# Causal latent attention block with post-layer-norms and an fp8-rounded linear layer

A Trainium2 kernel in raw Bass, and a series of changes to it. Each change is traced through the code, then its result is given.

The kernel computes causal attention for 2048 rows and 16 heads of width 8, then a residual with layer norm, a linear layer on fp8-rounded activations and a second residual with layer norm. The scalar and vector engines split the projected q and k into three bf16 parts, which go through DRAM into `q_aug` and `k_aug`, so that one matmul sums all nine part products. Heads run three to a `Fori` trip: PE interleaves score tiles, value groups and the coming heads' max tiles, the scalar engine exponentiates into the ring `probs`, gpsimd masks diagonal blocks and the vector engine reduces the maxima. Hand-written semaphores give all the order between engines; the per-head ones exist in three copies, and `sync` clears the previous head's copy in each step that has `more` set.

## The inputs

The reference program's inputs, by name, type and shape:

~~~text
L0_attn_hidden_states: float32 [1, 2048, 128]
L0_attn_Wq: float32 [128, 128]
L0_attn_Wk_down: float32 [64, 128]
L0_attn_Wv_down: float32 [64, 128]
L0_attn_q_to_latent: float32 [16, 8, 64]
L0_attn_v_up: float32 [16, 64, 8]
L0_attn_Wout: float32 [128, 128]
L0_ffn_weight: float32 [128, 128]
L0_ffn_bias: float32 [128]
~~~

## The kernel

This version passes the check below. Parts that the changes do not touch are left out, as marked.

~~~python
import concourse.bass as bass
from concourse import mybir
from contextlib import ExitStack
def postln_block_kernel(nc, x, xT, wqT, wk_down, wv_down, q2lT, v_upT, woutT, ffn_wT, ffn_bias, out):
    f32, bf16, f16 = mybir.dt.float32, mybir.dt.bfloat16, mybir.dt.float16
    fp8 = mybir.dt.float8e4
    ALU, ACT, AX = mybir.AluOpType, mybir.ActivationFunctionType, mybir.AxisListType
    T, E = x.shape
    L = wk_down.shape[0]
    H = 16
    D = E // H
    BT = 128
    NB = T // BT
    CW = 512
    NC = T // CW
    BC = CW // BT
    PARTS = 3
    ROWS = PARTS * PARTS * D
    PAD = 96
    AUG = 128
    VW = 32
    HW = D + 1
    SCALE = 1.0 / 8.0
    EPS = 1e-5
    assert L == 64 and ROWS == 72
    S_TILES = [(i, c, min(CW, (i + 1) * BT - c * CW)) for i in range(NB) for c in range(i // BC + 1)]
    NS = len(S_TILES)
    DIAGONALS = [u for u, (i, c, w) in enumerate(S_TILES) if c == i // BC]
    GROUPS = [[j] for j in range(2 * BC)] + [[8, 9], [10, 11], [12, 13, 14, 15]]
    NG = len(GROUPS)
    def tiles_of(js):
        out = []
        for n, j in enumerate(js):
            c0 = j // BC
            for c in range(c0, NC):
                o = (j - BC * c0) * BT if c == c0 else 0
                out.append((j, c, o, (n * (NC - c0) + c - c0) * CW))
        return out
    TILES = [tiles_of(js) for js in GROUPS]
    FIRST = [sum(len(t) for t in TILES[:n]) for n in range(NG + 1)]
    NT = FIRST[NG]
    LAST_TILES, LAST_ENDS = [], []
    for c in range(NC):
        for j0 in range(0, BC * (c + 1), BC):
            LAST_TILES.append([(j, c, max(j - BC * c, 0) * BT, (j - j0) * CW) for j in range(j0, j0 + BC)])
        LAST_ENDS.append(len(LAST_TILES))
    LAST_NG = len(LAST_TILES)
    LAST_FIRST = [BC * n for n in range(LAST_NG + 1)]
    def layout(last):
        return (LAST_TILES, LAST_FIRST) if last else (TILES, FIRST)
    UNROLL = 3
    S_RING, T_RING, P_RING = 3, 3, 3
    EARLY = 20
    assert NS == NT and H % UNROLL == 1 and sorted(sum(GROUPS, [])) == list(range(NB))
    with ExitStack() as ctx:
        def sb(name, shape, dt=f32):
            return ctx.enter_context(nc.sbuf_tensor(name, shape, dt))
        def sem(name):
            return ctx.enter_context(nc.semaphore(name))
        x_sb = sb("x_sb", [BT, NB, E])
        xT_sb = sb("xT_sb", [E, T])
        wqT_sb = sb("wqT_sb", [E, E])
        wk_sb = sb("wk_sb", [L, E])
        wv_sb = sb("wv_sb", [L, E])
        q2l_sb = sb("q2l_sb", [L, E])
        vup_sb = sb("vup_sb", [L, E])
        wout_sb = sb("wout_sb", [E, E])
        wf_sb = sb("wf_sb", [E, E])
        bias_sb = sb("bias_sb", [BT, E])
        wkh_sb = sb("wkh_sb", [E, E])
        wvh_sb = sb("wvh_sb", [E, E])
        rest = sb("rest", [E, 2, CW])
        q_parts = sb("q_parts", [E, PARTS, T], bf16)
        k_parts = sb("k_parts", [E, PARTS, T], bf16)
# ... lines 75 to 77 left out
        v_head = sb("v_head", [BT, UNROLL, NB, VW])
        probs = sb("probs", [BT, P_RING, T])
        ctx_sb = sb("ctx_sb", [BT, CW])
        heads = sb("heads", [BT, NB, E])
# ... lines 82 to 109 left out
        s_bank = [ctx.enter_context(nc.psum_tensor(f"s_bank{n}", [BT, CW], f32)) for n in range(S_RING)]
        t_bank = [ctx.enter_context(nc.psum_tensor(f"t_bank{n}", [BT, CW], f32)) for n in range(T_RING)]
        o_bank = ctx.enter_context(nc.psum_tensor("o_bank", [BT, CW], f32))
        misc = ctx.enter_context(nc.psum_tensor("misc", [BT, CW], f32))
        turned = misc[:, 0:NB * UNROLL * HW].rearrange("p (b r) -> p b r", r=UNROLL * HW)
        max_t = misc[0:PARTS * NB, CW - BT // 2:].bitcast(bf16)
        q_dram = nc.dram_tensor("q_parts_dram", [E, PARTS, T], bf16, kind="Internal").ap()
        k_dram = nc.dram_tensor("k_parts_dram", [E, PARTS, T], bf16, kind="Internal").ap()
# ... lines 118 to 137 left out
        def head_sems(name):
            return [sem(f"{name}{b}") for b in range(UNROLL)]
# ... lines 140 to 156 left out
        HEAD_SEMS = [cleared, qk_loaded, max_loaded, s_ready, s_reduced, max_ready, max_split, max_turned, max_copied,
# ... lines 158 to 167 left out
        z_stats = sem("z_stats")
        z_moments = sem("z_moments")
        z_dev = sem("z_dev")
        z_inverted = sem("z_inverted")
        z_shift = sem("z_shift")
        y_ready = sem("y_ready")
        y_rounded = sem("y_rounded")
        yb_ready = sem("yb_ready")
        y_biased = sem("y_biased")
        y_turned = sem("y_turned")
        y_copied = sem("y_copied")
        ffn_ready = sem("ffn_ready")
        ffn_rounded = sem("ffn_rounded")
        r_ready = sem("r_ready")
        r_stats = sem("r_stats")
        r_moments = sem("r_moments")
        r_dev = sem("r_dev")
        r_inverted = sem("r_inverted")
        r_shift = sem("r_shift")
        out_ready = sem("out_ready")
        last_out_ready = sem("last_out_ready")
        weights_ready = sem("weights_ready")
        root_steps = sem("root_steps")
        stored = sem("stored")
        CONSTANTS, PRESETS = 11 + UNROLL, 2
        LOOPS = (H - 2) // UNROLL
        QK_LOADS, MAX_LOADS = 16 * (PARTS + 1), 16
        SPLIT_AFTER, TURN_MAX_AFTER = 7, 9
        block = ctx.enter_context(nc.Block())
        banks = t_bank + [o_bank]
        chunk_bank = s_bank + [o_bank]
        LAST = (H - 1) % UNROLL
        WEIGHT_STEPS = 9
        @block.sync
        def _(sp):
            def load_xT(c):
                cs = slice(c * CW, (c + 1) * CW)
                sp.dma_start(xT_sb[:, cs], xT[:, cs]).then_inc(xT_loaded[c], 16)
            sp.dma_start(wqT_sb[:], wqT).then_inc(q_weights_loaded, 16)
            load_xT(0)
            sp.dma_start(wk_sb[:], wk_down).then_inc(k_weights_loaded, 16)
# ... lines 209 to 213 left out
            def store_parts(n):
                c, is_k = n // 2, n % 2
                cs = slice(c * CW, (c + 1) * CW)
                dst, src, done = (k_dram, k_parts, k_stored) if is_k else (q_dram, q_parts, q_stored)
                sp.wait_ge(third_part, n + 1)
                sp.dma_start(dst[:, :, cs], src[:, :, cs]).then_inc(done[c], 16)
            def load_head(h, b, cs, done):
                width, size = cs.stop - cs.start, PARTS * D
                k_rows = k_dram[bass.ds(h * D, D), :, cs].rearrange("d j t -> (d j) t").rearrange("(o r) t -> o r t", o=1)
                sp.dma_start(k_aug[0:ROWS, b, cs], k_rows.broadcast_to([PARTS, size, width])).then_inc(done, 16)
                for i in range(PARTS):
                    q_rows = q_dram[bass.ds(h * D, D), i:i + 1, cs]
                    sp.dma_start(q_aug[i * size:(i + 1) * size, b, cs],
                                 q_rows.broadcast_to([D, PARTS, width])).then_inc(done, 16)
            def load_chunk(c):
                sp.wait_ge(q_stored[c], 16)
                sp.wait_ge(k_stored[c], 16)
                load_head(0, 0, slice(c * CW, (c + 1) * CW), chunk_loaded[c])
            def load_max(b):
                sp.wait_ge(max_copied[b], 1)
                sp.dma_start(q_aug[PAD:PAD + PARTS, b, :], max_rows[:]).then_inc(max_loaded[b], 16)
# ... lines 235 to 246 left out
            def step(h, b, more):
                nxt, old = (b + 1) % UNROLL, (b + 2) % UNROLL
                if more:
                    sp.wait_ge(t_exped[b], FIRST[2] + 1)
                    sp.wait_ge(p_used[b], 2)
                    sp.wait_ge(v_ready[nxt], 1)
                    for sems in HEAD_SEMS:
                        sp.sem_clear(sems[old])
                    sp.sem_inc(cleared[b], 1)
                    load_head(h + 2, old, slice(0, T), qk_loaded[old])
                load_max(nxt)
# ... lines 258 to 272 left out
        def _(pool):
# ... lines 274 to 286 left out
            pool.wait_ge(constants, 6)
            pool.memset(eps[:], EPS).then_inc(constants, 1)
            pool.wait_ge(constants, 7)
            pool.memset(q_aug[64:128, 1:UNROLL, :].bitcast(f32), 0.0).then_inc(constants, 1)
# ... lines 291 to 305 left out
            def copy_values(h, b):
                pool.tensor_copy(v_head[:, b, :, b * HW:b * HW + D], v_all[:, :, bass.ds(h * D, D)]).then_inc(v_ready[b], 1)
            def split_max(b, first=False):
                done = max_split[b]
                pool.wait_ge(max_ready[b], 1)
                if not first:
                    pool.wait_ge(max_turned[(b + 2) % UNROLL], 1)
                pool.tensor_copy(max_parts[:, 0, :], neg_max[:]).then_inc(done, 1)
                pool.wait_ge(done, 1)
                pool.tensor_tensor(max_rest[:], neg_max[:], max_parts[:, 0, :], ALU.subtract).then_inc(done, 1)
                pool.wait_ge(done, 2)
                pool.tensor_copy(max_parts[:, 1, :], max_rest[:]).then_inc(done, 1)
                pool.wait_ge(done, 3)
                pool.tensor_tensor(max_parts[:, 2, :], max_rest[:], max_parts[:, 1, :], ALU.subtract).then_inc(done, 1)
            def mask_group(b, n, last=False):
                tiles, start = layout(last)
                for k, (j, c, o, col) in enumerate(tiles[n]):
                    if c == j // BC:
                        pool.wait_ge(t_exped[b], start[n] + k + 1)
                        d = probs[:, (b * NG + n) % P_RING, col + o:col + o + BT]
                        pool.affine_select(out=d, in_=d, compare_op=ALU.is_ge, fill=0.0, base=0,
                                           pattern=[[1, BT]], channel_multiplier=-1).then_inc(masked[b], 1)
            pool.wait_ge(values_copied, NC)
            copy_values(0, 0)
            split_max(0, first=True)
            mask_group(0, 0)
            mask_group(0, 1)
            def step(h, b, last_next=False):
                nxt, old = (b + 1) % UNROLL, (b + 2) % UNROLL
                pool.wait_ge(p_used[old], NG)
                copy_values(h + 1, nxt)
                for n in range(2, NG):
                    mask_group(b, n)
                    if n == SPLIT_AFTER:
                        split_max(nxt)
                mask_group(nxt, 0, last_next)
                mask_group(nxt, 1, last_next)
            with pool.Fori(0, LOOPS) as it:
                for k in range(UNROLL):
                    step(it * UNROLL + k, k)
            for h in range(LOOPS * UNROLL, H - 1):
                step(h, h % UNROLL, h + 2 == H)
            steps = [0]
            def root_step(ins):
                ins.then_inc(root_steps, 1)
                steps[0] += 1
                pool.wait_ge(root_steps, steps[0])
            def invert_deviation(c):
                cs = slice(c * BC, (c + 1) * BC)
                v, a, g = root[:, 0, :], root[:, 1, :], rstd[:, 0, cs]
                pool.wait_ge(z_moments, c + 1)
                root_step(pool.tensor_scalar(v, mv[:, 0, cs, 1], EPS, None, ALU.add))
                root_step(pool.tensor_scalar(g.bitcast(mybir.dt.int32), v.bitcast(mybir.dt.int32), -0.5,
                                             float(0x5F3759DF), ALU.mult, ALU.add))
                for k in range(3):
                    root_step(pool.tensor_tensor(a, g, g, ALU.mult))
                    root_step(pool.tensor_tensor(a, a, v, ALU.mult))
                    root_step(pool.tensor_scalar(a, a, -0.5, 1.5, ALU.mult, ALU.add))
                    ins = pool.tensor_tensor(g, g, a, ALU.mult)
                    if k < 2:
                        root_step(ins)
                ins.then_inc(z_inverted, 1)
            for n in range(2, LAST_NG):
                mask_group(LAST, n, True)
                if n == LAST_ENDS[2] - 1:
                    invert_deviation(0)
            for c in range(NC):
                pool.wait_ge(y_ready, c + 1)
                pool.wait_ge(y_rounded, c + 1)
                for t in range(c * BC, (c + 1) * BC):
                    ins = pool.tensor_tensor(y[:, t, :], y[:, t, :], bias_sb[:], ALU.add)
                ins.then_inc(y_biased, 1)
        @block.scalar
        def _(act):
            def part(n, p):
                c = n // 2
                return (k_parts if n % 2 else q_parts)[:, p, c * CW:(c + 1) * CW]
            for n in range(2 * NC + 1):
                if n < 2 * NC:
                    act.wait_ge(projected, n + 1)
                    act.activation(part(n, 0), banks[n % 4][:], ACT.Copy).then_inc(first_part, 1)
                if n == 0:
                    act.wait_ge(k_folded, 1)
                    act.activation(wkh_sb[:], misc[:, 0:E], ACT.Copy, scale=SCALE).then_inc(k_folded_sb, 1)
                if n >= 1:
                    act.wait_ge(rest_ready, n)
                    act.activation(part(n - 1, 1), rest[:, (n - 1) % 2, :], ACT.Copy).then_inc(second_part, 1)
            act.wait_ge(v_folded, 1)
            act.activation(wvh_sb[:], misc[:, E:2 * E], ACT.Copy).then_inc(v_folded_sb, 1)
            for c in range(NC):
                act.wait_ge(projected, 2 * NC + c + 1)
                act.activation(v_all[:, c * BC:(c + 1) * BC, :].rearrange("p b e -> p (b e)"),
                               banks[c][:], ACT.Copy).then_inc(values_copied, 1)
            def exp_group(b, n, first=False, last=False):
                if n >= P_RING:
                    act.wait_ge(p_used[b], n - P_RING + 1)
                elif not first:
                    act.wait_ge(p_used[(b + 2) % UNROLL], NG + n - P_RING + 1)
                tiles, start = layout(last)
                for k, (j, c, o, col) in enumerate(tiles[n]):
                    u = start[n] + k
                    act.wait_ge(t_ready[b], u + 1)
                    act.activation(probs[:, (b * NG + n) % P_RING, col + o:col + CW],
                                   t_bank[(b * NT + u) % T_RING][:, o:CW], ACT.Exp).then_inc(t_exped[b], 1)
            def copy_max(b, first=False):
                if not first:
                    act.wait_ge(max_loaded[(b + 2) % UNROLL], MAX_LOADS)
                act.wait_ge(max_turned[b], 1)
                act.activation(max_rows[:], max_t, ACT.Copy).then_inc(max_copied[b], 1)
            def copy_sums(b):
                act.wait_ge(p_used[b], NG)
                act.activation(ctx_sb[:], o_bank[:], ACT.Copy).then_inc(o_copied[b], 1)
            copy_max(0, first=True)
            exp_group(0, 0, first=True)
            exp_group(0, 1, first=True)
            def step(b, last_next=False):
                nxt = (b + 1) % UNROLL
                for n in range(2, NG):
                    exp_group(b, n)
                    if n == TURN_MAX_AFTER:
                        copy_max(nxt)
                exp_group(nxt, 0, last=last_next)
                if b == UNROLL - 1:
                    copy_sums(b)
                exp_group(nxt, 1, last=last_next)
            with act.Fori(0, LOOPS) as it:
                for k in range(UNROLL):
                    step(k)
            for h in range(LOOPS * UNROLL, H - 1):
                step(h % UNROLL, h + 2 == H)
            for n in range(1, LAST_NG):
                if n >= 2:
                    exp_group(LAST, n, last=True)
                if n in LAST_ENDS:
                    c = LAST_ENDS.index(n)
                    act.wait_ge(p_used[LAST], n)
                    act.activation(ctx_sb[:, c * BT:(c + 1) * BT], chunk_bank[c][:, 0:BT],
                                   ACT.Copy).then_inc(sums_copied, 1)
            def deviation(c, which, moments, done):
                cs = slice(c * BC, (c + 1) * BC)
                act.wait_ge(moments, c + 1)
                act.activation(dev[:, which, cs], mv[:, which, cs, 1], ACT.Sqrt, bias=eps[:]).then_inc(done, 1)
            def copy_heads(c):
                act.wait_ge(heads_turned, c + 1)
                act.activation(heads_t[:, c, :], chunk_bank[c][:], ACT.Copy).then_inc(heads_copied, 1)
            def copy_y(c):
                act.wait_ge(y_turned, c + 1)
                act.activation(y_t[:, c, :], chunk_bank[c][:, 0:CW // 2].bitcast(bf16), ACT.Copy).then_inc(y_copied, 1)
            def round_ffn(c):
                act.wait_ge(ffn_ready, c + 1)
                act.activation(f_h[:, c * BC:(c + 1) * BC, :].rearrange("p b e -> p (b e)"), chunk_bank[c][:],
                               ACT.Copy).then_inc(ffn_rounded, 1)
            def norm(c, which, src, dst, inverted, shifted, steps, done):
                act.wait_ge(inverted, c + 1)
                act.wait_ge(shifted, steps)
                for t in range(c * BC, (c + 1) * BC):
                    ins = act.activation(dst[:, t, :], src[:, t, :], ACT.Identity, bias=shift[:, which, t:t + 1],
                                         scale=rstd[:, which, t:t + 1])
                ins.then_inc(done, 1)
            def first_norm(c):
                norm(c, 0, z, y, z_inverted, z_shift, c, y_ready)
            def second_norm(c):
                norm(c, 1, y, z, r_inverted, r_shift, c + 1, out_ready)
            def widen_y(c):
                act.wait_ge(y_rounded, c + 1)
                act.activation(y_b[:, c * BC:(c + 1) * BC, :], y8[:, c * BC:(c + 1) * BC, :],
                               ACT.Copy).then_inc(yb_ready, 1)
            deviation(1, 0, z_moments, z_dev)
            copy_y(0)
            first_norm(1)
            copy_heads(3)
            round_ffn(0)
            deviation(2, 0, z_moments, z_dev)
            widen_y(1)
            copy_y(1)
            first_norm(2)
            round_ffn(1)
            deviation(0, 1, r_moments, r_dev)
            widen_y(2)
            copy_y(2)
            deviation(3, 0, z_moments, z_dev)
            round_ffn(2)
            first_norm(3)
# ... lines 489 to 498 left out
        def _(pe):
            pe.wait_ge(q_weights_loaded, 16)
            for n in range(2 * NC):
                c, is_k = n // 2, n % 2
                if n == 1:
                    pe.wait_ge(k_weights_loaded, 32)
                    pe.matmul(misc[:, 0:E], wk_sb[:], q2l_sb[:], start=True, stop=True).then_inc(k_folded, 1)
                    pe.wait_ge(k_folded_sb, 1)
                if not is_k:
                    pe.wait_ge(xT_loaded[c], 16)
                if n >= 4:
                    pe.wait_ge(rest_ready, n - 3)
                pe.matmul(banks[n % 4][:], (wkh_sb if is_k else wqT_sb)[:], xT_sb[:, c * CW:(c + 1) * CW],
                          start=True, stop=True).then_inc(projected, 1)
            pe.wait_ge(v_weights_loaded, 32)
            pe.matmul(misc[:, E:2 * E], wv_sb[:], vup_sb[:], start=True, stop=True).then_inc(v_folded, 1)
            def project_values(i):
                c, t = i // BC, i * BT
                if i == 0:
                    pe.wait_ge(v_folded_sb, 1)
                pe.wait_ge(rest_ready, NC + c + 1)
                mm = pe.matmul(banks[c][:, t - c * CW:t - c * CW + BT], xT_sb[:, t:t + BT], wvh_sb[:],
                               start=True, stop=True)
                if i % BC == BC - 1:
                    mm.then_inc(projected, 1)
            def max_tile(b, u, first=False):
                i, c, w = S_TILES[u]
                bank = s_bank[(b * NS + u) % S_RING]
                if u >= S_RING:
                    pe.wait_ge(s_reduced[b], u - S_RING + 1)
                elif not first:
                    pe.wait_ge(s_reduced[(b + 2) % UNROLL], NS + u - S_RING + 1)
                pe.matmul(bank[:, 0:w], q_aug[0:PAD, b, i * BT:(i + 1) * BT],
                          k_aug[0:PAD, b, c * CW:c * CW + w], start=True, stop=True).then_inc(s_ready[b], 1)
            def score_tile(b, n, k, first=False, last=False):
                tiles, start = layout(last)
                j, c, o, col = tiles[n][k]
                u = start[n] + k
                if u >= T_RING:
                    pe.wait_ge(t_exped[b], u - T_RING + 1)
                elif not first:
                    pe.wait_ge(t_exped[(b + 2) % UNROLL], NT + u - T_RING + 1)
                pe.matmul(t_bank[(b * NT + u) % T_RING][:, o:CW], k_aug[:, b, j * BT:(j + 1) * BT],
                          q_aug[:, b, c * CW + o:(c + 1) * CW], start=True, stop=True).then_inc(t_ready[b], 1)
            def score_group(b, n, max_tiles, first=False, last=False):
                for k in range(len(layout(last)[0][n])):
                    score_tile(b, n, k, first, last)
                    if max_tiles:
                        max_tile(*max_tiles.pop(0))
            def value_group(b, n):
                if n == 0 and b == 0:
                    pe.wait_ge(o_copied[UNROLL - 1], 1)
                pe.wait_ge(t_exped[b], FIRST[n + 1])
                for m, j in enumerate(GROUPS[n]):
                    pe.wait_ge(masked[b], j + 1)
                    c0 = j // BC
                    cols = probs[:, (b * NG + n) % P_RING, m * (NC - c0) * CW:(m + 1) * (NC - c0) * CW]
                    cols = cols.rearrange("p (c q t) -> p c q t", q=BC, t=BT)
                    sums = o_bank[:].rearrange("p (c t) -> p c t", t=BT)
                    for q in range(BC):
                        lo = c0 if BC * c0 + q >= j else c0 + 1
                        if lo < NC:
                            mm = pe.matmul(sums[q * VW:(q + 1) * VW, lo:NC, :], v_head[:, b, j, :],
                                           cols[:, lo - c0:, q, :], start=j == 0 and b == 0,
                                           stop=lo == NC - 1 and BC * lo + q == j and b == UNROLL - 1)
                mm.then_inc(p_used[b], 1)
            def turn_sums(b):
                pe.wait_ge(o_copied[b], 1)
                for c in range(NC):
                    mm = pe.matmul(turned[:, c * BC:(c + 1) * BC, :].rearrange("p b r -> p (b r)"),
                                   ctx_sb[:, c * BT:(c + 1) * BT], sel[:].rearrange("p b r -> p (b r)"),
                                   start=True, stop=True)
                mm.then_inc(ctx_turned[b], 1)
            def turn_max(b):
                pe.wait_ge(max_split[b], 4)
                pe.transpose(max_t, max_parts[:].rearrange("p a b -> p (a b)"), ident_b[:]).then_inc(max_turned[b], 1)
            for u, (i, c, w) in enumerate(S_TILES):
                if i % BC == 0 and c == 0:
                    pe.wait_ge(chunk_loaded[i // BC], QK_LOADS)
                max_tile(0, u, first=True)
                if c == i // BC:
                    project_values(i)
            pe.wait_ge(qk_loaded[1], QK_LOADS)
            early = [(1, u) for u in range(EARLY)]
            for _ in range(6):
                max_tile(*early.pop(0))
            turn_max(0)
            while len(early) > 8:
                max_tile(*early.pop(0))
            pe.wait_ge(values_copied, NC)
            pe.wait_ge(max_loaded[0], MAX_LOADS)
            score_group(0, 0, early, first=True)
            score_group(0, 1, early, first=True)
            def step(b, more2):
                nxt, old = (b + 1) % UNROLL, (b + 2) % UNROLL
                tiles = [(nxt, u) for u in range(EARLY, NS)]
                tiles += [(old, u) for u in range(EARLY)] if more2 else []
                pe.wait_ge(v_ready[b], 1)
                for n in range(NG):
                    if n == 1 and b == 0:
                        pe.wait_ge(normalised[old], 1)
                    value_group(b, n)
                    if n + 2 < NG:
                        if n + 2 == SPLIT_AFTER and more2:
                            pe.wait_ge(cleared[b], 1)
                        if n + 2 == SPLIT_AFTER + 1 and more2:
                            pe.wait_ge(qk_loaded[old], QK_LOADS)
                        score_group(b, n + 2, tiles)
                        if n + 2 == TURN_MAX_AFTER:
                            turn_max(nxt)
                    else:
                        if n + 2 == NG:
                            pe.wait_ge(max_loaded[nxt], MAX_LOADS)
                        score_group(nxt, n + 2 - NG, tiles, last=not more2)
                assert not tiles
                if b == UNROLL - 1:
                    pe.wait_ge(max_copied[nxt], 1)
                    turn_sums(b)
# ... lines 617 to 619 left out
            for h in range(LOOPS * UNROLL, H - 1):
                step(h % UNROLL, h + 2 < H)
            def last_value_part(n, part):
                if part == 0:
                    pe.wait_ge(t_exped[LAST], LAST_FIRST[n + 1])
# ... lines 625 to 635 left out
            def turn_last_sums(c):
                pe.wait_ge(sums_copied, c + 1)
                pe.matmul(chunk_bank[c][:, 0:BC * HW].rearrange("p (b r) -> p b r", r=HW),
                          ctx_sb[:, c * BT:(c + 1) * BT], sel[:, :, 0:HW], start=True, stop=True).then_inc(sums_turned, 1)
            def turn_heads(c):
                pe.wait_ge(heads_ready, c + 1)
                for b in range(BC):
                    mm = pe.transpose(chunk_bank[c][:, b * BT:(b + 1) * BT], heads[:, c * BC + b, :], ident_f[:])
                mm.then_inc(heads_turned, 1)
            def project_out(c, blocks=range(BC)):
                pe.wait_ge(heads_copied, c + 1)
                for b in blocks:
                    mm = pe.matmul(chunk_bank[c][:, b * BT:(b + 1) * BT], heads_t[:, c, b * BT:(b + 1) * BT],
                                   wout_sb[:], start=True, stop=True)
                if b == BC - 1:
                    mm.then_inc(attn_ready, 1)
            def turn_y(c):
                pe.wait_ge(yb_ready, c + 1)
                for b in range(BC):
                    mm = pe.transpose(chunk_bank[c][:, b * BT // 2:(b + 1) * BT // 2].bitcast(bf16),
                                      y_b[:, c * BC + b, :], ident_b[:])
                mm.then_inc(y_turned, 1)
            def linear(c):
                pe.wait_ge(y_copied, c + 1)
                for b in range(BC):
                    mm = pe.matmul(chunk_bank[c][:, b * BT:(b + 1) * BT], y_t[:, c, b * BT:(b + 1) * BT],
                                   w_q[:], start=True, stop=True)
                mm.then_inc(ffn_ready, 1)
            pe.wait_ge(tail_loaded, 64)
            pe.wait_ge(v_ready[LAST], 1)
            for n in range(LAST_NG):
# ... lines 667 to 670 left out
                for k in range(BC):
                    if k == BC // 2:
                        last_value_part(n, 1)
                    if n + 2 < LAST_NG:
                        score_tile(LAST, n + 2, k, last=True)
                    for c, end in enumerate(LAST_ENDS[:-1]):
                        if n == end and k == 1:
                            turn_last_sums(c)
                        if n == end + 1 and k == 1:
                            turn_heads(c)
                        if n == end + 2 and k % 2 and c < 2:
                            project_out(c, range(k - 1, k + 1))
            project_out(2)
# ... lines 684 to 688 left out
            linear(1)
            turn_y(2)
            linear(2)
            turn_y(3)
            linear(3)
        @block.vector
        def _(dve):
            last = UNROLL - 1
            dve.memset(tile_max[:], -3.0e38).then_inc(p_used[last], NG)
            dve.memset(rstd[:, 0, :], 0.0).then_inc(o_copied[last], 1)
            dve.memset(recip[:], 0.0).then_inc(normalised[last], 1)
            dve.memset(q_aug[64:128, 0, :].bitcast(f32), 0.0).then_inc(preset, 1)
            dve.memset(k_aug[64:96, 0, :].bitcast(f32), 0.0).then_inc(preset, 1)
            dve.wait_ge(constants, 2)
            dve.tensor_copy(sel[:], ident_f[:].rearrange("p (q r) -> p q r", q=BC)[:, :, 0:UNROLL * HW]).then_inc(preset, 1)
            def part(n, p):
                c = n // 2
                return (k_parts if n % 2 else q_parts)[:, p, c * CW:(c + 1) * CW]
            for n in range(2 * NC + 1):
                if n < 2 * NC:
                    dve.wait_ge(first_part, n + 1)
                    if n >= 2:
                        dve.wait_ge(third_part, n - 1)
                    dve.tensor_tensor(rest[:, n % 2, :], banks[n % 4][:], part(n, 0),
                                      ALU.subtract).then_inc(rest_ready, 1)
                if n >= 1:
                    dve.wait_ge(second_part, n)
                    dve.tensor_tensor(part(n - 1, 2), rest[:, (n - 1) % 2, :], part(n - 1, 1),
                                      ALU.subtract).then_inc(third_part, 1)
            def reduce_tile(b, u):
                i, c, w = S_TILES[u]
                dve.wait_ge(s_ready[b], u + 1)
                scores, top = s_bank[(b * NS + u) % S_RING][:, 0:w], tile_max[:, b, i, c:c + 1]
                if c == i // BC:
                    if i >= BC:
                        dve.wait_ge(s_reduced[b], DIAGONALS[i - BC] + 1)
                    ins = dve.tensor_tensor_reduce(masked_scores[:, i % BC, 0:w], scores, mask[:, CW - w:], 1.0, -3.0e38,
                                                   ALU.add, ALU.max, top)
                else:
                    ins = dve.tensor_reduce(top, scores, AX.X, ALU.max)
                ins.then_inc(s_reduced[b], 1)
            def negate_max(b):
                dve.wait_ge(s_reduced[b], NS)
                dve.tensor_reduce(neg_max[:], tile_max[:, b], AX.X, ALU.max, negate=True).then_inc(max_ready[b], 1)
            def normalise(h, b):
                sums = turned.rearrange("p b (k r) -> p b k r", r=HW)
                out_heads = heads[:].rearrange("p b (h d) -> p b h d", d=D)[:, :, bass.ds(h - (UNROLL - 1), UNROLL), :]
                dve.wait_ge(ctx_turned[b], 1)
                dve.reciprocal(recip[:], sums[:, :, :, D]).then_inc(recip_ready, 1)
                dve.wait_ge(recip_ready, 1)
                dve.sem_clear(recip_ready)
                dve.tensor_tensor(out_heads, sums[:, :, :, 0:D],
                                  recip[:].rearrange("p b (k o) -> p b k o", o=1).broadcast_to([BT, NB, UNROLL, D]),
                                  ALU.mult).then_inc(normalised[b], 1)
            dve.wait_ge(constants, 5)
            for u in range(NS):
# ... lines 745 to 748 left out
            def step(h, b, more2):
                nxt, old = (b + 1) % UNROLL, (b + 2) % UNROLL
                for u in range(EARLY, NS):
                    reduce_tile(nxt, u)
                negate_max(nxt)
                if more2:
                    for u in range(EARLY):
                        reduce_tile(old, u)
                if b == UNROLL - 1:
                    normalise(h, b)
# ... lines 759 to 763 left out
            count = [0]
            def weight_step(ins):
                ins.then_inc(weights_ready, 1)
                count[0] += 1
                dve.wait_ge(weights_ready, count[0])
# ... lines 769 to 780 left out
            def chunk(tensor, c):
                return tensor[:, c * BC:(c + 1) * BC]
            def flat(tensor, c):
                return chunk(tensor, c).rearrange("p b e -> p (b e)")
            def copy_last_sums(c):
                dve.wait_ge(p_used[LAST], LAST_ENDS[c])
                dve.tensor_copy(ctx_sb[:, c * BT:(c + 1) * BT], chunk_bank[c][:, 0:BT]).then_inc(sums_copied, 1)
            def normalise_last(c):
                sums = chunk_bank[c][:, 0:BC * HW].rearrange("p (b d) -> p b d", d=HW)
                inverse = chunk(recip, c)[:, :, 0:1]
                dve.wait_ge(sums_turned, c + 1)
                dve.reciprocal(inverse, sums[:, :, D:HW]).then_inc(sums_inverted, 1)
                dve.wait_ge(sums_inverted, c + 1)
                dve.tensor_tensor(chunk(heads, c)[:, :, E - D:], sums[:, :, 0:D],
                                  inverse.broadcast_to([BT, BC, D]), ALU.mult).then_inc(heads_ready, 1)
            def copy_heads(c):
                dve.wait_ge(heads_turned, c + 1)
                dve.tensor_copy(heads_t[:, c, :], chunk_bank[c][:]).then_inc(heads_copied, 1)
            def moments(c, which, src, stats_done, done):
                for t in range(c * BC, (c + 1) * BC):
                    dve.bn_stats(stats[:, which, t, :], src[:, t, :]).then_inc(stats_done, 1)
                for t in range(c * BC, (c + 1) * BC):
                    dve.wait_ge(stats_done, t + 1)
                    ins = dve.bn_aggr(mv[:, which, t, :], stats[:, which, t, :])
                ins.then_inc(done, 1)
            def residual(c):
                dve.wait_ge(attn_ready, c + 1)
                dve.tensor_tensor(flat(z, c), chunk_bank[c][:], flat(x_sb, c), ALU.add).then_inc(z_ready, 1)
                dve.wait_ge(z_ready, c + 1)
                moments(c, 0, z, z_stats, z_moments)
            def first_norm(c):
                dve.wait_ge(z_inverted, c + 1)
                dve.wait_ge(z_moments, c + 1)
                for t in range(c * BC, (c + 1) * BC):
                    ins = dve.tensor_scalar(y[:, t, :], z[:, t, :], mv[:, 0, t, 0:1], rstd[:, 0, t:t + 1],
                                            ALU.subtract, ALU.mult)
                ins.then_inc(y_ready, 1)
                round_y(c)
                dve.wait_ge(y_rounded, c + 1)
                dve.tensor_copy(chunk(y_b, c), chunk(y8, c)).then_inc(yb_ready, 1)
            def round_y(c):
                dve.wait_ge(y_ready, c + 1)
                dve.tensor_copy(chunk(y8, c), chunk(y, c), saturate=False).then_inc(y_rounded, 1)
            def second_residual(c):
                dve.wait_ge(y_biased, c + 1)
                dve.wait_ge(ffn_rounded, c + 1)
                dve.tensor_tensor(chunk(y, c), chunk(y, c), chunk(f_h, c), ALU.add).then_inc(r_ready, 1)
                dve.wait_ge(r_ready, c + 1)
                moments(c, 1, y, r_stats, r_moments)
            def scale_shift(c, which, moments_done, dev_ready, steps, inverted, shifted):
                rs = chunk(rstd[:, which], c)
                dve.wait_ge(dev_ready, steps)
                dve.reciprocal(rs, chunk(dev[:, which], c)).then_inc(inverted, 1)
                dve.wait_ge(inverted, c + 1)
                dve.wait_ge(moments_done, c + 1)
                dve.scalar_tensor_tensor(out=chunk(shift[:, which], c), in0=chunk(mv[:, which], c)[:, :, 0],
                                         scalar=-1.0, in1=rs, op0=ALU.mult, op1=ALU.mult).then_inc(shifted, 1)
            def last_norm(c):
                dve.wait_ge(r_dev, c + 1)
                dve.reciprocal(chunk(rstd[:, 1], c), chunk(dev[:, 1], c)).then_inc(r_inverted, 1)
                dve.wait_ge(r_inverted, c + 1)
                dve.wait_ge(r_moments, c + 1)
                for t in range(c * BC, (c + 1) * BC):
                    ins = dve.tensor_scalar(z[:, t, :], y[:, t, :], mv[:, 1, t, 0:1], rstd[:, 1, t:t + 1],
                                            ALU.subtract, ALU.mult)
                ins.then_inc(last_out_ready, 1)
            def first_scale(c):
                scale_shift(c, 0, z_moments, z_dev, c, z_inverted, z_shift)
            def second_scale(c):
                scale_shift(c, 1, r_moments, r_dev, c + 1, r_inverted, r_shift)
# ... lines 851 to 877 left out
_INS = ["x", "xT", "wqT", "wk_down", "wv_down", "q2lT", "v_upT", "woutT", "ffn_wT", "ffn_bias"]
def kernel(L0_attn_hidden_states, L0_attn_Wq, L0_attn_Wk_down, L0_attn_Wv_down, L0_attn_q_to_latent,
# ... lines 880 to 885 left out
    T, E = x.shape
    H, D, L = L0_attn_q_to_latent.shape
# ... lines 888 to 901 left out
    for name in _INS:
        a = np.ascontiguousarray(laid[name])
        arrays[f"in_{name}"] = a
        args.append(nc.dram_tensor(f"in_{name}", a.shape, _mybir.dt.from_np(a.dtype), kind="ExternalInput").ap())
    out = nc.dram_tensor("out", (T, E), _mybir.dt.from_np(x.dtype), kind="ExternalOutput").ap()
# ... lines 907 to 910 left out
~~~

## The check

Each version is built for the chip and then run in the instruction-level simulator with its race detector on. The run must end, and the outputs must be finite and agree with the reference within bounds. A version can fail by a data race (a PSUM bank conflict among them), a semaphore race, a deadlock, NaN or inf, wrong values, a read of memory that it has not written, or a refusal by the build. The simulator fills memory that was never written with NaN and refuses most reads of bytes that still belong to an earlier tile.

## Change 1, to the kernel above

~~~diff
--- before.py
+++ after.py
@@ -380,16 +380,23 @@
             def part(n, p):
                 c = n // 2
                 return (k_parts if n % 2 else q_parts)[:, p, c * CW:(c + 1) * CW]
-            for n in range(2 * NC + 1):
-                if n < 2 * NC:
-                    act.wait_ge(projected, n + 1)
-                    act.activation(part(n, 0), banks[n % 4][:], ACT.Copy).then_inc(first_part, 1)
-                if n == 0:
-                    act.wait_ge(k_folded, 1)
-                    act.activation(wkh_sb[:], misc[:, 0:E], ACT.Copy, scale=SCALE).then_inc(k_folded_sb, 1)
-                if n >= 1:
-                    act.wait_ge(rest_ready, n)
-                    act.activation(part(n - 1, 1), rest[:, (n - 1) % 2, :], ACT.Copy).then_inc(second_part, 1)
+            def take_first(n):
+                act.wait_ge(projected, n + 1)
+                act.activation(part(n, 0), banks[n % 4][:], ACT.Copy).then_inc(first_part, 1)
+            def take_second(n):
+                act.wait_ge(rest_ready, n + 1)
+                act.activation(part(n, 1), rest[:, n % 2, :], ACT.Copy).then_inc(second_part, 1)
+            take_first(0)
+            act.wait_ge(k_folded, 1)
+            act.activation(wkh_sb[:], misc[:, 0:E], ACT.Copy, scale=SCALE).then_inc(k_folded_sb, 1)
+            take_second(0)
+            take_first(1)
+            take_second(1)
+            for n in range(2, 2 * NC):
+                take_first(n)
+                if n > 2:
+                    take_second(n - 1)
+            take_second(2 * NC - 1)
             act.wait_ge(v_folded, 1)
             act.activation(wvh_sb[:], misc[:, E:2 * E], ACT.Copy).then_inc(v_folded_sb, 1)
             for c in range(NC):
~~~

On the scalar engine, the loop that makes the first and second bf16 parts becomes `take_first` and `take_second`, with parts 0 and 1 each finished before the next begins and later parts overlapped as before. Two things are to be checked: whether each `rest_ready` count that `take_second` awaits is reached without a later `first_part`, and whether `second_part` counts still name the part that `vector` reads.

The vector loop raises `rest_ready` to n+1 with part n's first subtraction. Ahead of it stand waits for `first_part` at n+1 and, from n=2, `third_part` at n-1. The scalar queue begins `take_first(0)`, `take_second(0)`, `take_first(1)`, `take_second(1)`, so the counts 1 and 2 awaited there need `first_part` 1 and 2, both already raised. For n>=2, `third_part` n-1 needs `second_part` n-1, which part n-2's `take_second` raised earlier on the same queue. PE awaits `rest_ready` at n-3 for n>=4, a count that part n-4's `take_second` has already seen. No awaited count depends on a later `take_first`.

`take_second` runs for 0 and 1, for 2 to 6 inside the loop (n=3 to 7), then for 7: eight increments in index order. The Trainium skill's PSUM page calls ScalarE's queue a strict FIFO, so a count of n means parts 0 to n-1 are written. Vector waits for `second_part` at n and reads `part(n - 1, 1)`. It rewrites `rest[:, n % 2, :]` only after `third_part` n-1, hence after both reads of part n-2.

Verdict: it passes the check.

Result: the version passed the check.

## Change 2, to the kernel above

~~~diff
--- before.py
+++ after.py
@@ -704,17 +704,22 @@
             def part(n, p):
                 c = n // 2
                 return (k_parts if n % 2 else q_parts)[:, p, c * CW:(c + 1) * CW]
-            for n in range(2 * NC + 1):
-                if n < 2 * NC:
-                    dve.wait_ge(first_part, n + 1)
-                    if n >= 2:
-                        dve.wait_ge(third_part, n - 1)
-                    dve.tensor_tensor(rest[:, n % 2, :], banks[n % 4][:], part(n, 0),
-                                      ALU.subtract).then_inc(rest_ready, 1)
-                if n >= 1:
-                    dve.wait_ge(second_part, n)
-                    dve.tensor_tensor(part(n - 1, 2), rest[:, (n - 1) % 2, :], part(n - 1, 1),
-                                      ALU.subtract).then_inc(third_part, 1)
+            def subtract_first(n):
+                dve.wait_ge(first_part, n + 1)
+                if n >= 2:
+                    dve.wait_ge(third_part, n - 1)
+                dve.tensor_tensor(rest[:, n % 2, :], banks[n % 4][:], part(n, 0), ALU.subtract).then_inc(rest_ready, 1)
+            def subtract_second(n):
+                dve.wait_ge(second_part, n + 1)
+                dve.tensor_tensor(part(n, 2), rest[:, n % 2, :], part(n, 1), ALU.subtract).then_inc(third_part, 1)
+            for n in range(2):
+                subtract_first(n)
+                subtract_second(n)
+            for n in range(2, 2 * NC):
+                subtract_first(n)
+                if n > 2:
+                    subtract_second(n - 1)
+            subtract_second(2 * NC - 1)
             def reduce_tile(b, u):
                 i, c, w = S_TILES[u]
                 dve.wait_ge(s_ready[b], u + 1)
~~~

On the vector engine, the subtraction loop becomes `subtract_first` and `subtract_second`, with parts 0 and 1 each finished before the next begins and later parts overlapped as before. Two things are to be checked: whether `second_part` can reach each count awaited by `subtract_second` while the scalar loop keeps its order, and whether `rest[:, n % 2, :]` is rewritten only after its previous contents were read.

`subtract_second(n)` awaits `second_part` at n+1. The scalar loop raises that count in its iteration n+1, behind two waits: `projected` at n+2 for the next first copy (for n<7) and `rest_ready` at n+1. The latter comes from `subtract_first(n)`, which always stands ahead of `subtract_second(n)`. For n=0, `projected` 2 needs `k_folded_sb`, raised in scalar iteration 0. From part 4 on, PE awaits `rest_ready` at three below its part index, raised by a `subtract_first` four parts back. Nothing in the scalar loop waits for `third_part`, so every count from 1 to 8 is reached.

Slot `rest[:, n % 2, :]` is next written by part n+2's `subtract_first`, which awaits `third_part` at n+1. `subtract_second(n)` raises that count on finishing its own read, and it had awaited `second_part` n+1, raised when the scalar copy had read the slot. The awaited instruction is always queued earlier: seconds 0 and 1 precede first 2, and second 2 is issued in iteration 3, before first 4. Both readers are therefore done before each rewrite.

Verdict: it passes the check.

Result: the version passed the check.

## Change 3, on top of change 1

~~~diff
--- before.py
+++ after.py
@@ -552,6 +552,8 @@
                     score_tile(b, n, k, first, last)
                     if max_tiles:
                         max_tile(*max_tiles.pop(0))
+                if len(max_tiles) > 20 and n == 4:
+                    max_tile(*max_tiles.pop(0))
             def value_group(b, n):
                 if n == 0 and b == 0:
                     pe.wait_ge(o_copied[UNROLL - 1], 1)
@@ -711,17 +713,22 @@
             def part(n, p):
                 c = n // 2
                 return (k_parts if n % 2 else q_parts)[:, p, c * CW:(c + 1) * CW]
-            for n in range(2 * NC + 1):
-                if n < 2 * NC:
-                    dve.wait_ge(first_part, n + 1)
-                    if n >= 2:
-                        dve.wait_ge(third_part, n - 1)
-                    dve.tensor_tensor(rest[:, n % 2, :], banks[n % 4][:], part(n, 0),
-                                      ALU.subtract).then_inc(rest_ready, 1)
-                if n >= 1:
-                    dve.wait_ge(second_part, n)
-                    dve.tensor_tensor(part(n - 1, 2), rest[:, (n - 1) % 2, :], part(n - 1, 1),
-                                      ALU.subtract).then_inc(third_part, 1)
+            def subtract_first(n):
+                dve.wait_ge(first_part, n + 1)
+                if n >= 2:
+                    dve.wait_ge(third_part, n - 1)
+                dve.tensor_tensor(rest[:, n % 2, :], banks[n % 4][:], part(n, 0), ALU.subtract).then_inc(rest_ready, 1)
+            def subtract_second(n):
+                dve.wait_ge(second_part, n + 1)
+                dve.tensor_tensor(part(n, 2), rest[:, n % 2, :], part(n, 1), ALU.subtract).then_inc(third_part, 1)
+            for n in range(2):
+                subtract_first(n)
+                subtract_second(n)
+            for n in range(2, 2 * NC):
+                subtract_first(n)
+                if n > 2:
+                    subtract_second(n - 1)
+            subtract_second(2 * NC - 1)
             def reduce_tile(b, u):
                 i, c, w = S_TILES[u]
                 dve.wait_ge(s_ready[b], u + 1)
~~~

The vector subtractions are split into `subtract_first` and `subtract_second` with the first two parts done singly, and `score_group` issues one more `max_tile` after group 4 when over 20 remain. Two things are to be checked: whether the scalar and vector orders satisfy each other's `rest_ready` and `second_part` waits, and whether every `max_tile` on `old` is issued after the wait on `qk_loaded[old]`.

Both engines now follow one order: first 0, second 0, first 1, second 1, first 2, first 3, second 2, and so on to second 7. `take_second(n)` awaits `subtract_first(n)`, which sits at an earlier position; `subtract_second(n)` awaits `take_second(n)` at its own position. Those waits close no circle.

In `step` with `more2`, `tiles` holds 20 tiles of `nxt`, then 20 of `old`. Groups 2 to 7 have 4, 4, 3, 3, 3 and 3 score tiles, so in the version it starts from they pop exactly the 20 `nxt` tiles. After group 4, 11 are popped and 29 remain; 29 > 20, so one more goes. The third pop of group 7 is now the 21st, `(old, 0)`.

The wait on `qk_loaded[old]` stands before group 8. Before group 7 PE awaits `cleared[b]`, but `sync` raises it before issuing `load_head(h + 2, old, ...)`. `max_tile` itself waits only for its bank. PE thus reads `k_aug[0:PAD, b, ...]` with b=`old` while that DMA may be writing rows 0 to 71: a data race.

Verdict: it fails with a data race.

Result: the version failed with a data race.

~~~text
RaceCondition: Single-core race (core 0)
READ(k_aug) without proper synchronization with prior op WRITE(k_aug) that updates qk_loaded2 to 16, but this READ only waited on qk_loaded2 >= 0. The prior op is SDMA packets on HWDGE queue of SP (qSPDynamicHW) engines 0,1,2 (#38 on engine 0).
Prior Instruction I-146 :  SP DMACopy out=[dt.bfloat16@k_aug_set+4096:[[6144, 72], [1, 1], [1, 2048]], R64[SP_bcreg0_lo:SP_bcreg0_hi]] in=[dt.bfloat16@k_parts_dram_set:R[SP_tmp_144][[0, 3], [2048, 24], [1, 2048]], R64[SP_bcreg0_lo:SP_bcreg0_hi]] queue=qSPDynamicHW mode=Copy oob_is_err=True cce_op=AluOpType.bypass single_packet=False ant_dge_precooked=False  update:S[qk_loaded2]+=16
[cut]
~~~

## Change 4, on top of change 1

~~~diff
--- before.py
+++ after.py
@@ -49,7 +49,7 @@
     def layout(last):
         return (LAST_TILES, LAST_FIRST) if last else (TILES, FIRST)
     UNROLL = 3
-    S_RING, T_RING, P_RING = 3, 3, 3
+    S_RING, T_RING, P_RING = 3, 3, 4
     EARLY = 20
     assert NS == NT and H % UNROLL == 1 and sorted(sum(GROUPS, [])) == list(range(NB))
     with ExitStack() as ctx:
@@ -711,17 +711,22 @@
             def part(n, p):
                 c = n // 2
                 return (k_parts if n % 2 else q_parts)[:, p, c * CW:(c + 1) * CW]
-            for n in range(2 * NC + 1):
-                if n < 2 * NC:
-                    dve.wait_ge(first_part, n + 1)
-                    if n >= 2:
-                        dve.wait_ge(third_part, n - 1)
-                    dve.tensor_tensor(rest[:, n % 2, :], banks[n % 4][:], part(n, 0),
-                                      ALU.subtract).then_inc(rest_ready, 1)
-                if n >= 1:
-                    dve.wait_ge(second_part, n)
-                    dve.tensor_tensor(part(n - 1, 2), rest[:, (n - 1) % 2, :], part(n - 1, 1),
-                                      ALU.subtract).then_inc(third_part, 1)
+            def subtract_first(n):
+                dve.wait_ge(first_part, n + 1)
+                if n >= 2:
+                    dve.wait_ge(third_part, n - 1)
+                dve.tensor_tensor(rest[:, n % 2, :], banks[n % 4][:], part(n, 0), ALU.subtract).then_inc(rest_ready, 1)
+            def subtract_second(n):
+                dve.wait_ge(second_part, n + 1)
+                dve.tensor_tensor(part(n, 2), rest[:, n % 2, :], part(n, 1), ALU.subtract).then_inc(third_part, 1)
+            for n in range(2):
+                subtract_first(n)
+                subtract_second(n)
+            for n in range(2, 2 * NC):
+                subtract_first(n)
+                if n > 2:
+                    subtract_second(n - 1)
+            subtract_second(2 * NC - 1)
             def reduce_tile(b, u):
                 i, c, w = S_TILES[u]
                 dve.wait_ge(s_ready[b], u + 1)
~~~

The `probs` ring grows from three slots to four, and the vector subtractions are split into `subtract_first` and `subtract_second` with the first two parts done singly. Two things are to be checked: whether `exp_group` overwrites a `probs` slot only after its last reader, also across `Fori` iterations, and whether all its waits on the previous head's `p_used` are passed before `sync` clears that semaphore.

`exp_group` writes slot `(b * NG + n) % P_RING` with `NG` = 11. Within a trip the indices run from 0 to 32, and group n>=4 awaits `p_used[b]` at n-3, the count raised by the slot's last reader. But 33 % 4 = 1: group 10 of b=2 lies in slot 32 % 4 = 0, and so does group 0 of the next trip's b=0. That group awaits only 11 + 0 - 4 + 1 = 8 on `p_used[2]`, while the slot's reader raises 11. This is an overwrite fault, first possible when head 3 follows head 2.

Head 0 breaks sooner. Its group 3 awaits `p_used[2]` at 11, the value preset by the vector memset of `tile_max`. `p_used` counts restart per head, so `sync` clears that semaphore too, after `t_exped[0]` reaches `FIRST[2] + 1` = 9, `p_used[0]` 2 and `v_ready[1]` 1. The ninth exponential is group 2's first tile; group 3's wait stands behind the twelfth. None of the three counts needs that wait to have passed, so the clear can come first. The scalar engine then waits on a zeroed count that rises again only after its own later work: a semaphore race.

Verdict: it fails with a semaphore race.

Result: the version failed with a semaphore race.

~~~text
SemaphoreRace: SP (I-131) clears semaphore 170:p_used2 from 11 to 0 and is not ordered after Activation (I-814)'s wait for it >= 11, which this update can make false again: on hardware the wait may pass before that, after it, or never.
~~~

## Change 5, on top of change 2

~~~diff
--- before.py
+++ after.py
@@ -49,7 +49,7 @@
     def layout(last):
         return (LAST_TILES, LAST_FIRST) if last else (TILES, FIRST)
     UNROLL = 3
-    S_RING, T_RING, P_RING = 3, 3, 3
+    S_RING, T_RING, P_RING = 3, 3, 4
     EARLY = 20
     assert NS == NT and H % UNROLL == 1 and sorted(sum(GROUPS, [])) == list(range(NB))
     with ExitStack() as ctx:
@@ -187,7 +187,6 @@
         out_ready = sem("out_ready")
         last_out_ready = sem("last_out_ready")
         weights_ready = sem("weights_ready")
-        root_steps = sem("root_steps")
         stored = sem("stored")
         CONSTANTS, PRESETS = 11 + UNROLL, 2
         LOOPS = (H - 2) // UNROLL
@@ -345,30 +344,8 @@
                     step(it * UNROLL + k, k)
             for h in range(LOOPS * UNROLL, H - 1):
                 step(h, h % UNROLL, h + 2 == H)
-            steps = [0]
-            def root_step(ins):
-                ins.then_inc(root_steps, 1)
-                steps[0] += 1
-                pool.wait_ge(root_steps, steps[0])
-            def invert_deviation(c):
-                cs = slice(c * BC, (c + 1) * BC)
-                v, a, g = root[:, 0, :], root[:, 1, :], rstd[:, 0, cs]
-                pool.wait_ge(z_moments, c + 1)
-                root_step(pool.tensor_scalar(v, mv[:, 0, cs, 1], EPS, None, ALU.add))
-                root_step(pool.tensor_scalar(g.bitcast(mybir.dt.int32), v.bitcast(mybir.dt.int32), -0.5,
-                                             float(0x5F3759DF), ALU.mult, ALU.add))
-                for k in range(3):
-                    root_step(pool.tensor_tensor(a, g, g, ALU.mult))
-                    root_step(pool.tensor_tensor(a, a, v, ALU.mult))
-                    root_step(pool.tensor_scalar(a, a, -0.5, 1.5, ALU.mult, ALU.add))
-                    ins = pool.tensor_tensor(g, g, a, ALU.mult)
-                    if k < 2:
-                        root_step(ins)
-                ins.then_inc(z_inverted, 1)
             for n in range(2, LAST_NG):
                 mask_group(LAST, n, True)
-                if n == LAST_ENDS[2] - 1:
-                    invert_deviation(0)
             for c in range(NC):
                 pool.wait_ge(y_ready, c + 1)
                 pool.wait_ge(y_rounded, c + 1)
@@ -380,16 +357,23 @@
             def part(n, p):
                 c = n // 2
                 return (k_parts if n % 2 else q_parts)[:, p, c * CW:(c + 1) * CW]
-            for n in range(2 * NC + 1):
-                if n < 2 * NC:
-                    act.wait_ge(projected, n + 1)
-                    act.activation(part(n, 0), banks[n % 4][:], ACT.Copy).then_inc(first_part, 1)
-                if n == 0:
-                    act.wait_ge(k_folded, 1)
-                    act.activation(wkh_sb[:], misc[:, 0:E], ACT.Copy, scale=SCALE).then_inc(k_folded_sb, 1)
-                if n >= 1:
-                    act.wait_ge(rest_ready, n)
-                    act.activation(part(n - 1, 1), rest[:, (n - 1) % 2, :], ACT.Copy).then_inc(second_part, 1)
+            def take_first(n):
+                act.wait_ge(projected, n + 1)
+                act.activation(part(n, 0), banks[n % 4][:], ACT.Copy).then_inc(first_part, 1)
+            def take_second(n):
+                act.wait_ge(rest_ready, n + 1)
+                act.activation(part(n, 1), rest[:, n % 2, :], ACT.Copy).then_inc(second_part, 1)
+            take_first(0)
+            act.wait_ge(k_folded, 1)
+            act.activation(wkh_sb[:], misc[:, 0:E], ACT.Copy, scale=SCALE).then_inc(k_folded_sb, 1)
+            take_second(0)
+            take_first(1)
+            take_second(1)
+            for n in range(2, 2 * NC):
+                take_first(n)
+                if n > 2:
+                    take_second(n - 1)
+            take_second(2 * NC - 1)
             act.wait_ge(v_folded, 1)
             act.activation(wvh_sb[:], misc[:, E:2 * E], ACT.Copy).then_inc(v_folded_sb, 1)
             for c in range(NC):
@@ -445,6 +429,10 @@
                 cs = slice(c * BC, (c + 1) * BC)
                 act.wait_ge(moments, c + 1)
                 act.activation(dev[:, which, cs], mv[:, which, cs, 1], ACT.Sqrt, bias=eps[:]).then_inc(done, 1)
+            def first_deviation(c):
+                deviation(c, 0, z_moments, z_dev)
+            def second_deviation(c):
+                deviation(c, 1, r_moments, r_dev)
             def copy_heads(c):
                 act.wait_ge(heads_turned, c + 1)
                 act.activation(heads_t[:, c, :], chunk_bank[c][:], ACT.Copy).then_inc(heads_copied, 1)
~~~

The `probs` ring grows to four slots, gpsimd's `invert_deviation` and `root_steps` are removed, the scalar part loop is reordered, and two deviation helpers are defined. Two things are to be checked: whether some remaining instruction writes chunk 0 of `rstd[:, 0]` and supplies its `z_inverted` increment, and whether the `p_used` waits in `exp_group` cover the last reader of each `probs` slot.

The deleted `invert_deviation(0)` wrote chunk 0 of `rstd[:, 0]` and raised `z_inverted` once; the diff adds neither, and its two helpers are only defined. The scalar `first_norm(1)` awaits `z_shift` from a `scale_shift` whose reciprocal adds one to `z_inverted` and which then waits for `c + 1` = 2. One increment short, vector could not get past its own `first_norm(0)`, which stands ahead of that `scale_shift` and awaits `z_inverted` at 1, but that wait comes only after all full heads.

In `exp_group`, group n>=4 awaits `p_used[b]` at n-3, its slot's last reader. Across trips this fails: 33 % 4 = 1 puts group 10 of b=2 and group 0 of b=0 both in slot 0, with a wait for 8 where 11 is needed. That needs head 3.

Head 0 comes first. Its group 3 awaits `p_used[2]` at 11, preset by vector. `p_used` counts restart per head, and `sync` clears the copy of `old` = 2 once `t_exped[0]` is 9, `p_used[0]` 2 and `v_ready[1]` 1. Count 9 is group 2's first tile; group 3's wait follows tile 12. Nothing orders the clear behind that wait, which is a semaphore race.

Verdict: it fails with a semaphore race.

Result: the version failed with a semaphore race.

~~~text
SemaphoreRace: SP (I-131) clears semaphore 170:p_used2 from 11 to 0 and is not ordered after Activation (I-786)'s wait for it >= 11, which this update can make false again: on hardware the wait may pass before that, after it, or never.
~~~

## Change 6, on top of change 2

~~~diff
--- before.py
+++ after.py
@@ -380,16 +380,23 @@
             def part(n, p):
                 c = n // 2
                 return (k_parts if n % 2 else q_parts)[:, p, c * CW:(c + 1) * CW]
-            for n in range(2 * NC + 1):
-                if n < 2 * NC:
-                    act.wait_ge(projected, n + 1)
-                    act.activation(part(n, 0), banks[n % 4][:], ACT.Copy).then_inc(first_part, 1)
-                if n == 0:
-                    act.wait_ge(k_folded, 1)
-                    act.activation(wkh_sb[:], misc[:, 0:E], ACT.Copy, scale=SCALE).then_inc(k_folded_sb, 1)
-                if n >= 1:
-                    act.wait_ge(rest_ready, n)
-                    act.activation(part(n - 1, 1), rest[:, (n - 1) % 2, :], ACT.Copy).then_inc(second_part, 1)
+            def take_first(n):
+                act.wait_ge(projected, n + 1)
+                act.activation(part(n, 0), banks[n % 4][:], ACT.Copy).then_inc(first_part, 1)
+            def take_second(n):
+                act.wait_ge(rest_ready, n + 1)
+                act.activation(part(n, 1), rest[:, n % 2, :], ACT.Copy).then_inc(second_part, 1)
+            take_first(0)
+            act.wait_ge(k_folded, 1)
+            act.activation(wkh_sb[:], misc[:, 0:E], ACT.Copy, scale=SCALE).then_inc(k_folded_sb, 1)
+            take_second(0)
+            take_first(1)
+            take_second(1)
+            for n in range(2, 2 * NC):
+                take_first(n)
+                if n > 2:
+                    take_second(n - 1)
+            take_second(2 * NC - 1)
             act.wait_ge(v_folded, 1)
             act.activation(wvh_sb[:], misc[:, E:2 * E], ACT.Copy).then_inc(v_folded_sb, 1)
             for c in range(NC):
~~~

The scalar part loop becomes `take_first` and `take_second`, finishing parts 0 and 1 singly and overlapping later ones, the order that the vector engine already follows. Two things are to be checked: whether no wait on `first_part`, `rest_ready` or `second_part` depends on an instruction queued behind it, and whether each `rest` slot keeps its contents until `take_second` and `subtract_second` have read it.

Both queues now hold one sequence: first 0, second 0, first 1, second 1, first 2, first 3, second 2, first 4, second 3, and so on to first 7, second 6, second 7. `subtract_first(n)` awaits `first_part` n+1 from `take_first(n)`, at the same position. `take_second(n)` awaits `rest_ready` n+1 from `subtract_first(n)`, at an earlier one. `subtract_second(n)` awaits `second_part` n+1 from `take_second(n)`, at the same one. `take_first(n)` needs only `projected`; at n=1 PE holds that for `k_folded_sb`, raised between first 0 and second 0, and from n=4 for `rest_ready` n-3, part n-4's first subtraction, which is earlier. Scalar waits point strictly back and vector waits point back or level, so no wait needs an instruction behind it.

Part n lies in `rest[:, n % 2, :]` until part n+2's `subtract_first`, which awaits `third_part` at n+1. `subtract_second(n)` raises that count after reading the slot, and it started only when `second_part` showed that `take_second(n)` had read it. In the sequence second 0 and second 1 precede first 2 and first 3, and second 2 precedes first 4. Every rewrite follows both reads.

Verdict: it passes the check.

Result: the version passed the check.
